# A change to a kernel

A Trainium2 kernel in raw Bass. Each change is traced through the code before it is run; then its result is given, and at the end why.

## The inputs

From the reference program:

~~~python
kernel_name = 'mk_adaln_d1_jaxref_r4_3fa73c'
~~~

The reference program's inputs, by name, type and shape:

~~~text
L0_attn_h_t: float32 [4, 1024, 256]
L0_attn_W_DQ: float32 [256, 32]
L0_attn_b_DQ: float32 [32]
L0_attn_W_UQ: float32 [32, 1024]
L0_attn_b_UQ: float32 [1024]
L0_attn_W_DKV: float32 [256, 32]
L0_attn_b_DKV: float32 [32]
L0_attn_W_UK: float32 [32, 1024]
L0_attn_b_UK: float32 [1024]
L0_attn_W_UV: float32 [32, 1024]
L0_attn_b_UV: float32 [1024]
L0_attn_W_QR: float32 [32, 256]
L0_attn_b_QR: float32 [256]
L0_attn_W_KR: float32 [256, 32]
L0_attn_b_KR: float32 [32]
L0_attn_W_O: float32 [1024, 256]
L0_attn_b_O: float32 [256]
L0_ffn_router_w: float32 [8, 256]
L0_ffn_w1: float32 [8, 256, 1024]
L0_ffn_b1: float32 [8, 1024]
L0_ffn_w2: float32 [8, 1024, 256]
L0_ffn_b2: float32 [8, 256]
L0_c: float32 [4, 256]
L0_wmod: float32 [256, 1536]
~~~

## The kernel

This version passes the check below. Parts that the changes do not touch are left out, as marked.

~~~python
from contextlib import ExitStack
import numpy as np
import concourse.bass as bass
from concourse import mybir
fp32 = mybir.dt.float32
fp16 = mybir.dt.float16
bf16 = mybir.dt.bfloat16
i32 = mybir.dt.int32
u32 = mybir.dt.uint32
ALU = mybir.AluOpType
ACT = mybir.ActivationFunctionType
AX = mybir.AxisListType
P = 128
B, S, D = 4, 1024, 256
# ... lines 15 to 32 left out
FIRST = 4
# ... lines 34 to 36 left out
def adaln_block(nc, h_t, W_DQ, b_DQ, W_UQ, b_UQ, W_DKV, b_DKV, W_UK, b_UK, W_UV, b_UV, W_QR, b_QR,
# ... lines 38 to 48 left out
    with ctx:
# ... lines 50 to 571 left out
        both = sb(two, "both", [P, ST, DC])
# ... lines 573 to 803 left out
        gates_out = [sem(f"gates_out{n}") for n in range(2)]
        rows_out = [sem(f"rows_out{b}") for b in range(B)]
        collected = sem("collected")
        xb_clear = sem("xb_clear")
        xb_in = [sem(f"xb_in{n}") for n in range(FIRST)]
# ... lines 809 to 812 left out
        def rows_of(e, s):
            nc.gpsimd.indirect_dma_start(
                out=xb[:, s, :], out_offset=None, in_=token_rows,
                in_offset=bass.IndirectOffsetOnAxis(ap=who(e, s), axis=0),
                bounds_check=N - 1, oob_is_err=False).then_inc(xb_in[s], 16)
        HS = 3 * ST
        HN = 4
        spare = sb(four, "spare", [P, 4, KD * F], fp16)
        gb_row = spare[:].rearrange("p w n -> p (w n)").bitcast(fp32).rearrange("p (a t d) -> p a t d", a=2, t=ST)
        three = ExitStack()
        stage = sb(three, "stage", [P, 2, KD, P])
        hs = sb(three, "hs", [P, HS, D])
        hn = sb(three, "hn", [P, HN, D])
        hsT = sb(three, "hsT", [P, 2, KD, P])
        st3 = sb(three, "st3", [P, NT, 6])
        mv3 = sb(three, "mv3", [P, NT, 2])
        var3 = sb(three, "var3", [P, NT])
        rstd3 = sb(three, "rstd3", [P, NT])
        nmr3 = sb(three, "nmr3", [P, NT])
        top = sb(three, "top", [P, ST])
        below = sb(three, "below", [P, ST, E])
        ex = sb(three, "ex", [P, ST, E])
        ranked = sb(three, "ranked", [P, ST, E])
        best = sb(three, "best", [P, ST])
        onehot = sb(three, "onehot", [P, ST, E], fp16)
        seen = sb(three, "seen", [P, E])
        earlier = sb(three, "earlier", [P, E], fp16)
        picked = sb(three, "picked", [P, ST, E])
        pos = sb(three, "pos", [P, ST])
        start_of = sb(three, "start_of", [P, ST])
        kept = sb(three, "kept", [P, ST])
        slot_f = sb(three, "slot_f", [P, ST])
        moved = sb(three, "moved", [P, ST])
        total = sb(three, "total", [P, ST])
        to_slot = sb(three, "to_slot", [P, ST], i32)
        block_at = sb(three, "block_at", [P, ST], i32)
        lane_at = sb(three, "lane_at", [P, ST])
        block_hot = sb(three, "block_hot", [P, ST, BLOCKS], fp16)
        token_hot = sb(three, "token_hot", [P, 2, ST, BLOCKS], fp16)
        lane_hot = sb(three, "lane_hot", [P, ST, P], fp16)
        oT_ps = [ps(three, f"oT_ps{n}", [P, KD, P]) for n in range(2)]
        a_ps = [ps(three, f"a_ps{n}", [P, HALF]) for n in range(2)]
        tr_ps = [ps(three, f"tr_ps{n}", [P, KD, P]) for n in range(2)]
        lp_ps = [ps(three, f"lp_ps{n}", [P, 3, ST, E]) for n in range(2)]
        table_f = sb(three, "table_f", [P, 2, BLOCKS])
        o_turned = sem("o_turned")
        staged = sem("staged")
        projected = sem("projected")
        x1_done = sem("x1_done")
        stat3 = sem("stat3")
        mean3 = sem("mean3")
        var3_done = sem("var3_done")
        rstd3_done = sem("rstd3_done")
        shift3_done = sem("shift3_done")
        normal3 = sem("normal3")
        scaled3 = sem("scaled3")
        modulated = sem("modulated")
        turned = sem("turned")
        turned_out = sem("turned_out")
        logits = sem("logits")
        exps3 = sem("exps3")
        mod_turned = sem("mod_turned")
        router_done = sem("router_done")
        route = sem("route")
        pos_ready = sem("pos_ready")
        tabled = sem("tabled")
        weighted = sem("weighted")
        NROUTE = 22
        R_BELOW, R_ONEHOT, R_TOTAL, R_GATE, R_TOKENS = 2, 5, 14, 16, 22
        GROUP = 4
        NG = NT // GROUP
        SCALE_LAG, TURN_LAG, WEIGHT_LAG = 6, 7, 22
        def rounds():
            for g in range(NG + 3):
                for j in range(GROUP):
                    yield g, j, GROUP * g + j
        def gates(sp, b):
            sp.wait_ge(weighted, (b + 1) * ST)
            sp.dma_start(tbuf_tiles[:, b * ST:(b + 1) * ST, D:2 * D], gb_row[:, b % 2, :, :]).then_inc(gates_out[b % 2], 16)
        def routed_at(g):
            return g // 2 - 2 if g % 2 == 0 and g >= 4 else None
        def tabled_at(g):
            return g // 2 - 2 if g % 2 == 1 and g >= 5 else None
        with nc.Block() as block:
            @block.sync
            def _(sp):
                sp.dma_start(w1f[:], w1_e[0]).then_inc(w1_in, 16)
                sp.dma_start(w2f[:], w2_e[0]).then_inc(w2_in, 16)
                for b in range(B):
                    tiles = slice(b * ST, (b + 1) * ST)
                    sp.wait_ge(x1_done, (b + 1) * ST)
                    sp.dma_start(out_tiles[:, tiles, :], x1[:, tiles, :]).then_inc(tokens_out, 16)
                    sp.dma_start(tbuf_tiles[:, tiles, 0:D], x1[:, tiles, :]).then_inc(tokens_out, 16)
                    if b >= 2:
                        gates(sp, b - 2)
                    sp.wait_ge(modulated, (b + 1) * ST)
                    sp.dma_start(token_tiles[:, tiles, :], hs[:, b * ST % HS:b * ST % HS + ST, :]).then_inc(rows_out[b], 16)
            @block.scalar
            def _(ac):
                def stage_heads(n):
                    ac.wait_ge(o_turned, n + 1)
                    if n >= 2:
                        ac.wait_ge(projected, n - 1)
                    nc.scalar.activation(stage[:, n % 2, :, :], oT_ps[n % 2][:], ACT.Copy).then_inc(staged, 1)
                def normalise(n):
                    ac.wait_ge(shift3_done, n // GROUP + 1)
                    if n >= HN:
                        ac.wait_ge(turned, n - HN + 1)
                        ac.wait_ge(scaled3, n - HN + 1)
                    nc.scalar.activation(hn[:, n % HN, :], x1[:, n, :], ACT.Identity, scale=rstd3[:, n:n + 1],
                                         bias=nmr3[:, n:n + 1]).then_inc(normal3, 1)
                def take_turned(n):
                    ac.wait_ge(turned, n + 1)
                    if n >= 2:
                        ac.wait_ge(logits, n - 1)
                    nc.scalar.activation(hsT[:, n % 2, :, :], tr_ps[n % 2][:], ACT.Copy).then_inc(turned_out, 1)
                def exponentials(b):
                    ac.wait_ge(route, b * NROUTE + R_BELOW)
                    if b:
                        ac.wait_ge(route, (b - 1) * NROUTE + R_TOTAL)
                    nc.scalar.activation(ex[:], below[:], ACT.Exp).then_inc(exps3, 1)
                def weight(n):
                    b = n // ST
                    ac.wait_ge(route, b * NROUTE + R_GATE)
                    if b >= 2:
                        ac.wait_ge(gates_out[b % 2], 16)
                    nc.scalar.activation(gb_row[:, b % 2, n % ST, :], mod[:, b, GB, :], ACT.Copy,
                                         scale=gate_of[:, n:n + 1]).then_inc(weighted, 1)
                stage_heads(0)
                for g, j, n in rounds():
                    if n + 1 < NT:
                        stage_heads(n + 1)
                    if 0 <= n - TURN_LAG - 1 < NT:
                        take_turned(n - TURN_LAG - 1)
                    if 0 <= n - SCALE_LAG < NT:
                        normalise(n - SCALE_LAG)
                    if j == 1 and routed_at(g) is not None:
                        exponentials(routed_at(g))
                    if n - WEIGHT_LAG >= 0:
                        weight(n - WEIGHT_LAG)
                for n in range(NT + 3 * GROUP - WEIGHT_LAG, NT):
                    weight(n)
            @block.gpsimd
            def _(pool):
# ... lines 957 to 969 left out
                for g, j, n in rounds():
                    if j == 0 and 0 < g <= NG:
                        power(g - 1)
                    if 0 <= n - SCALE_LAG < NT:
                        multiply(n - SCALE_LAG)
                    if 0 <= n - SCALE_LAG - 1 < NT:
                        add_shift(n - SCALE_LAG - 1)
            @block.vector
            def _(v):
# ... lines 979 to 1006 left out
                def choose(b):
                    lg_ps = lp_ps[b % 2][:, 0, :, :]
                    at = b * NROUTE
# ... lines 1010 to 1019 left out
                def mark(b):
                    at = b * NROUTE
# ... lines 1022 to 1029 left out
                def place(b):
                    at = b * NROUTE + 7
                    tiles = slice(b * ST, (b + 1) * ST)
                    v.wait_ge(pos_ready, b + 1)
                    V.tensor_tensor(picked[:], lp_ps[b % 2][:, 1, :, :], onehot[:], ALU.mult).then_inc(route, 1)
                    V.tensor_reduce(seen[:], onehot[:].rearrange("p t e -> p e t"), AX.X, ALU.add).then_inc(route, 1)
                    v.wait_ge(route, at + 1)
                    V.tensor_reduce(pos[:], picked[:], AX.X, ALU.add).then_inc(route, 1)
                    v.wait_ge(route, at + 2)
                    if b:
                        V.tensor_tensor(earlier[:], earlier[:], seen[:], ALU.add).then_inc(route, 1)
                    else:
                        V.tensor_copy(earlier[:], seen[:]).then_inc(route, 1)
                    v.wait_ge(route, at + 3)
                    V.tensor_scalar(kept[:], pos[:], float(CAP), None, ALU.is_le).then_inc(route, 1)
                    V.tensor_tensor(slot_f[:], pos[:], start_of[:], ALU.add).then_inc(route, 1)
                def place_rest(b):
                    at = b * NROUTE + 7
                    tiles = slice(b * ST, (b + 1) * ST)
                    v.wait_ge(exps3, b + 1)
                    V.tensor_reduce(total[:], ex[:], AX.X, ALU.add).then_inc(route, 1)
                    v.wait_ge(route, at + 6)
                    V.scalar_tensor_tensor(moved[:], slot_f[:], trash[:], kept[:], ALU.subtract, ALU.mult).then_inc(route, 1)
                    v.wait_ge(route, at + 7)
                    V.reciprocal(gate_of[:, tiles], total[:]).then_inc(route, 1)
                    v.wait_ge(route, at + 8)
                    V.tensor_scalar(to_slot[:], moved[:], trash[:], None, ALU.add).then_inc(route, 1)
                    v.wait_ge(route, at + 10)
                    V.tensor_single_scalar(block_at[:], to_slot[:], 7, ALU.logical_shift_right).then_inc(route, 1)
                    v.wait_ge(route, at + 11)
                    V.scalar_tensor_tensor(lane_at[:], block_at[:], -float(P), to_slot[:], ALU.mult, ALU.add).then_inc(route, 1)
                def blocks(b):
                    at = b * NROUTE + 7
                    tiles = slice(b * ST, (b + 1) * ST)
                    v.wait_ge(route, at + 11)
                    if b:
                        v.wait_ge(tabled, b)
                    V.tensor_tensor(block_hot[:], block_of[:].unsqueeze(1).broadcast_to([P, ST, BLOCKS]),
                                    block_at[:].unsqueeze(2).broadcast_to([P, ST, BLOCKS]), ALU.is_equal).then_inc(route, 1)
                    v.wait_ge(route, at + 13)
                    V.tensor_tensor(token_hot[:], block_hot[:].unsqueeze(1).broadcast_to([P, 2, ST, BLOCKS]),
                                    token_parts[:, :, tiles].unsqueeze(3).broadcast_to([P, 2, ST, BLOCKS]), ALU.mult).then_inc(route, 1)
                def lanes(b):
                    at = b * NROUTE + 7
                    v.wait_ge(route, at + 12)
                    V.tensor_tensor(lane_hot[:], lane_of[:].unsqueeze(1).broadcast_to([P, ST, P]),
                                    lane_at[:].unsqueeze(2).broadcast_to([P, ST, P]), ALU.is_equal).then_inc(route, 1)
                def collect(b):
                    found = lp_ps[b % 2][:, 2, :, :].rearrange("p t e -> p (t e)")[:, 0:BLOCKS]
                    v.wait_ge(tabled, b + 1)
                    if b == 0:
                        V.tensor_scalar(table_f[:, 0, :], found, float(N), None, ALU.add).then_inc(collected, 1)
                    else:
                        v.wait_ge(collected, b)
                        to = table_f[:, b % 2, :] if b < B - 1 else slot_token[:]
                        V.tensor_tensor(to, found, table_f[:, (b - 1) % 2, :], ALU.add).then_inc(collected, 1)
                for g, j, n in rounds():
                    if n < NT:
                        residual(n)
                    if n == 0:
                        router_of_batches()
                    if 0 < n <= NT:
                        moments(n - 1)
                    if j == 0 and 0 < g <= NG:
                        variances(g - 1)
                    if n < NT:
                        spread(n)
                    if j == 1 and 0 < g <= NG:
# ... lines 1098 to 1109 stand in the diff
                place(B - 1)
                place_rest(B - 1)
                blocks(B - 1)
                lanes(B - 1)
                collect(B - 1)
                V.tensor_copy(counts[:], lp_ps[(B - 1) % 2][:, 2, :, :].rearrange("p t e -> p (t e)")[:, BLOCKS:BLOCKS + E]).then_inc(collected, 1)
            @block.tensor
            def _(te):
                mm = nc.tensor.matmul
                def turn_heads(n):
                    if n >= 2:
                        te.wait_ge(staged, n - 1)
                    for k in range(KD):
                        last = nc.tensor.transpose(oT_ps[n % 2][:, k, :], o_n[:, n, k * P:(k + 1) * P], ident[:])
                    last.then_inc(o_turned, 1)
                def project(n):
                    te.wait_ge(staged, n + 1)
                    if n >= 2:
                        te.wait_ge(x1_done, n - 1)
                    for a in range(KD):
                        last = mm(a_ps[n % 2][:, 0:D], stage[:, n % 2, a, :], projb[:, n // ST, a, :], start=a == 0, stop=a == KD - 1)
                    last.then_inc(projected, 1)
                def turn(n):
                    te.wait_ge(normal3, n + 1)
                    if n >= 2:
                        te.wait_ge(turned_out, n - 1)
                    if n == 0:
                        te.wait_ge(router_done, 2)
                    for k in range(KD):
                        last = nc.tensor.transpose(tr_ps[n % 2][:, k, :], hn[:, n % HN, k * P:(k + 1) * P], ident[:])
                    last.then_inc(turned, 1)
                def route_logits(n):
# ... lines 1142 to 1149 stand in the diff
                               rwT[:, k, :].unsqueeze(1).broadcast_to([P, ST, E]), start=k == 0, stop=False)
                    for k in range(KD):
                        last = mm(lp_ps[b % 2][:, 0, t, :], hsT[:, n % 2, k, :], router_b[:, b, k, :], start=False,
                                  stop=t == ST - 1 and k == KD - 1)
                    last.then_inc(logits, 1)
                def positions(b):
                    te.wait_ge(route, b * NROUTE + R_ONEHOT)
                    pos_ps = lp_ps[b % 2][:, 1, :, :]
                    flat = pos_ps.rearrange("p t e -> p (t e)")
                    mm(flat, upto16[:], onehot[:].rearrange("p t e -> p (t e)"), start=True, stop=False)
                    if b:
                        mm(pos_ps, ones16[:], earlier[:].unsqueeze(1).broadcast_to([P, ST, E]), start=False, stop=False)
                    for t in range(ST - 1):
                        last = mm(pos_ps[:, t + 1:ST, :], ones16[:], onehot[:, t, :].unsqueeze(1).broadcast_to([P, ST - 1 - t, E]),
                                  start=False, stop=t == ST - 2)
                    last.then_inc(pos_ready, 1)
                def table(b):
                    te.wait_ge(route, b * NROUTE + R_TOKENS)
                    found = lp_ps[b % 2][:, 2, :, :].rearrange("p t e -> p (t e)")[:, 0:BLOCKS]
                    for t in range(ST):
                        for part in range(2):
                            last = mm(found, lane_hot[:, t, :], token_hot[:, part, t, :],
                                      start=t == 0 and part == 0, stop=t == ST - 1 and part == 1)
                    if b == B - 1:
                        last = mm(lp_ps[b % 2][:, 2, :, :].rearrange("p t e -> p (t e)")[:, BLOCKS:BLOCKS + E], ones16[:], earlier[:],
                                  start=True, stop=True)
                    last.then_inc(tabled, 1)
                turn_heads(0)
                turn_heads(1)
                te.wait_ge(mod_rows_in, 16 * B)
                nc.tensor.transpose(tr_ps[0][:, 0, 0:4 * B], mod_rows[:], ident[0:4 * B, 0:4 * B]).then_inc(mod_turned, 1)
                for g, j, n in rounds():
                    if n + 2 < NT:
# ... lines 1183 to 1196 stand in the diff
        TILES = E * FIRST
        ALL = TILES + EXTRA
        RINGS, PLACES = 4, 6
        WIDTH = FIRST * P
        b2w = sb(four, "b2w", [P, 2, D])
        xh = sb(four, "xh", [P, 2, KD, WIDTH], fp16)
        xl = sb(four, "xl", [P, 2, KD, WIDTH], fp16)
        xe = sb(four, "xe", [P, PLACES, D])
        tbx = sb(four, "tbx", [P, PLACES, 2 * D])
        b2h = sb(four, "b2h", [P, D], fp16)
        b2l = sb(four, "b2l", [P, D], fp16)
        xeh = sb(four, "xeh", [P, 2, KD, P], fp16)
        xel = sb(four, "xel", [P, 2, KD, P], fp16)
        act_f = sb(four, "act_f", [P, 3, HALF])
        act_h = sb(four, "act_h", [P, FT, WIDTH], fp16)
        act_l = sb(four, "act_l", [P, FT, WIDTH], fp16)
        aeh = sb(four, "aeh", [P, 2, 2, 4, P], fp16)
        ael = sb(four, "ael", [P, 2, 2, 4, P], fp16)
        tb = sb(four, "tb", [P, FIRST, 2 * D])
        yo = sb(four, "yo", [P, FIRST, D])
        b2x = sb(four, "b2x", [P, D])
        notbehind = sb(four, "notbehind", [P, LATE, LATE])
        inuse = sb(four, "inuse", [P, LATE])
        before = sb(four, "before", [P, LATE, LATE])
        rank = sb(four, "rank", [P, LATE])
        rank_of = sb(four, "rank_of", [P, LATE])
        hot = sb(four, "hot", [P, EXTRA, LATE])
        late_token = sb(four, "late_token", [P, LATE])
        by_tile = sb(four, "by_tile", [P, EXTRA, LATE])
        token_sum = sb(four, "token_sum", [P, EXTRA])
        row_sum = sb(four, "row_sum", [P, EXTRA])
        extra_token = sb(four, "extra_token", [P, EXTRA], u32)
        extra_row = sb(four, "extra_row", [P, EXTRA], u32)
        diagonal = sb(four, "diagonal", [P, EXTRA])
        own_base = sb(four, "own_base", [P, 1])
        own_expert = sb(four, "own_expert", [P, 1], u32)
        expert_hot = sb(four, "expert_hot", [P, EXTRA, E])
        b1_terms = sb(four, "b1_terms", [P, EXTRA, FT, E])
        b1_extra = sb(four, "b1_extra", [P, EXTRA, FT])
        xt_ps = [ps(four, f"xt_ps{n}", [P, HALF]) for n in range(2)]
        g_ps4 = [ps(four, f"g_ps{n}", [P, HALF]) for n in range(RINGS)]
        y_ps = [ps(four, f"y_ps{n}", [P, HALF]) for n in range(2)]
        b2_in = [sem(f"b2_in{n}") for n in range(2)]
        xe_in = [sem(f"xe_in{n}") for n in range(PLACES)]
        tbx_in = [sem(f"tbx_in{n}") for n in range(PLACES)]
        tbx_clear = sem("tbx_clear")
        b2_split = sem("b2_split")
        b2x_in = sem("b2x_in")
        xe_clear = sem("xe_clear")
        planned = sem("planned")
        stored = [sem(f"stored{n}") for n in range(2)]
        weights_in = [sem(f"weights_in{n}") for n in range(PLACES)]
        xt_ready = sem("xt_ready")
        xh_done = sem("xh_done")
        xl_done = sem("xl_done")
        up_ready = sem("up_ready")
        gelu_done = sem("gelu_done")
        act_high = sem("act_high")
        act_low = sem("act_low")
        y_ready = sem("y_ready")
        y_based = sem("y_based")
        y_gated = sem("y_gated")
        y_whole = sem("y_whole")
        gathered = [sem(f"gathered{s}") for s in range(FIRST)]
        returned = [sem(f"returned{s}") for s in range(FIRST)]
# ... lines 1262 to 1270 left out
        with nc.Block() as block:
            @block.sync
            def _(sp):
# ... lines 1274 to 1281 left out
                for s in range(FIRST):
                    sp.wait_ge(xb_in[s], 16)
# ... lines 1284 to 1299 left out
            def _(pool):
# ... lines 1301 to 1350 left out
                pool.wait_ge(collected, B)
# ... lines 1352 to 1359 left out
                for n in range(2):
                    pool.wait_ge(gates_out[n], 16 * B // 2)
# ... lines 1362 to 1383 left out
                        send(e * FIRST + s)
                    if e == E - 1:
                        weights(PLACES - 1)
                    if e + 1 < E:
                        for s in range(FIRST):
                            fetch((e + 1) * FIRST + s)
                for r in range(EXTRA):
                    if r + PLACES < EXTRA:
                        weights(r + PLACES)
                        extra_rows(r + PLACES)
                    send(TILES + r)
                    if r + PLACES < EXTRA:
                        extra_fetch(r + PLACES)
            @block.scalar
            def _(ac):
                def rows_high(e, k):
                    ac.wait_ge(xt_ready, KD * e + k + 1)
                    nc.scalar.activation(xh[:, e % 2, k, :], xt_ps[k][:, 0:WIDTH], ACT.Copy).then_inc(xh_done, 1)
                def extra_rows_high(r):
                    ac.wait_ge(xt_ready, KD * E + r + 1)
                    if r >= 2:
                        ac.wait_ge(up_ready, FT * E + 2 * (r - 1))
                    nc.scalar.activation(xeh[:, r % 2].rearrange("p k n -> p (k n)"), xt_ps[r % 2][:, 0:KD * P], ACT.Copy).then_inc(xh_done, 1)
                def gelu(e, f):
                    i = FT * e + f
                    ac.wait_ge(up_ready, i + 1)
                    if i >= 3:
                        ac.wait_ge(act_low, i - 2)
                        ac.wait_ge(act_high, i - 2)
                    nc.scalar.activation(act_f[:, i % 3, 0:WIDTH], g_ps4[i % RINGS][:, 0:WIDTH], ACT.Gelu, bias=b1T[:, e, f:f + 1]).then_inc(gelu_done, 1)
                def extra_gelu(r, half):
                    i = FT * E + 2 * r + half
                    if r == 0 and half == 0:
                        ac.wait_ge(planned, PLAN_ALL)
                    ac.wait_ge(up_ready, i + 1)
                    ac.wait_ge(act_low, i - 2)
                    ac.wait_ge(act_high, i - 2)
                    for n in range(4):
                        at = slice(n * P, (n + 1) * P)
                        last = nc.scalar.activation(act_f[:, i % 3, at], g_ps4[i % RINGS][:, at], ACT.Gelu,
                                                    bias=b1_extra[:, r, 4 * half + n:4 * half + n + 1])
                    last.then_inc(gelu_done, 1)
                def high(e, f):
                    i = FT * e + f
                    if e:
                        ac.wait_ge(y_ready, FIRST * e)
                    ac.wait_ge(gelu_done, i + 1)
                    nc.scalar.activation(act_h[:, f, :], act_f[:, i % 3, 0:WIDTH], ACT.Copy).then_inc(act_high, 1)
                def extra_high(r, half):
                    i = FT * E + 2 * r + half
                    if r >= 2:
                        ac.wait_ge(y_ready, TILES + r - 1)
                    ac.wait_ge(gelu_done, i + 1)
                    nc.scalar.activation(aeh[:, r % 2, half].rearrange("p f n -> p (f n)"), act_f[:, i % 3, :], ACT.Copy).then_inc(act_high, 1)
                def up_weights_high(e):
                    ac.wait_ge(w1_in, 16 * (e + 1))
                    if e >= 2:
                        ac.wait_ge(stored[e % 2], 16 * (e // 2))
                    nc.scalar.activation(split[:, e % 2, 0, :], w1f[:].rearrange("p k f -> p (k f)"), ACT.Copy).then_inc(w1_high, 1)
                def down_weights_high(e):
                    ac.wait_ge(w2_in, 16 * (e + 1))
                    if e >= 2:
                        ac.wait_ge(stored[e % 2], 16 * (e // 2))
                    nc.scalar.activation(split[:, e % 2, 2, :], w2f[:].rearrange("p f d -> p (f d)"), ACT.Copy).then_inc(w2_high, 1)
                up_weights_high(0)
# ... lines 1449 to 1456 stand in the diff
                        gelu(e, f)
                        high(e, f - 1)
                        if e == 0 and f == 4:
                            up_weights_high(1)
                    high(e, FT - 1)
                    if e + 1 < E:
                        for k in range(KD):
                            rows_high(e + 1, k)
                        down_weights_high(e + 1)
                    if e + 2 < E:
                        up_weights_high(e + 2)
                extra_rows_high(0)
                extra_rows_high(1)
                for r in range(EXTRA):
                    extra_gelu(r, 0)
                    extra_high(r, 0)
                    extra_gelu(r, 1)
                    extra_high(r, 1)
                    if r + 2 < EXTRA:
                        extra_rows_high(r + 2)
            @block.vector
            def _(v):
                V = nc.vector
                def plan():
                    V.tensor_single_scalar(notbehind[:], behind[:], 0, ALU.is_ge).then_inc(planned, 1)
                    V.tensor_tensor(inuse[:].rearrange("p (e i) -> p e i", e=E), counts[:].unsqueeze(2).broadcast_to([P, E, ET - FIRST]),
                                    threshold[:].rearrange("p (e i) -> p e i", e=E), ALU.is_gt).then_inc(planned, 1)
                    v.wait_ge(planned, 2)
                    V.tensor_tensor(before[:], notbehind[:], inuse[:].unsqueeze(1).broadcast_to([P, LATE, LATE]), ALU.mult).then_inc(planned, 1)
                    v.wait_ge(planned, 3)
                    V.tensor_reduce(rank[:], before[:], AX.X, ALU.add).then_inc(planned, 1)
                    v.wait_ge(planned, 4)
                    V.tensor_tensor(rank_of[:], rank[:], inuse[:], ALU.mult).then_inc(planned, 1)
                    v.wait_ge(planned, 5)
                    V.tensor_tensor(hot[:], rank_of[:].unsqueeze(1).broadcast_to([P, EXTRA, LATE]),
                                    ordinal[:].unsqueeze(2).broadcast_to([P, EXTRA, LATE]), ALU.is_equal).then_inc(planned, 1)
                    V.tensor_scalar(late_token[:].rearrange("p (e i) -> p e i", e=E),
                                    slot_token[:].rearrange("p (e s) -> p e s", e=E)[:, :, FIRST:ET], -float(N), None, ALU.add).then_inc(planned, 1)
                    v.wait_ge(planned, 7)
                    V.tensor_tensor(by_tile[:], hot[:], late_token[:].unsqueeze(1).broadcast_to([P, EXTRA, LATE]), ALU.mult).then_inc(planned, 1)
                    v.wait_ge(planned, 8)
                    V.tensor_reduce(token_sum[:], by_tile[:], AX.X, ALU.add).then_inc(planned, 1)
                    v.wait_ge(planned, 9)
                    V.tensor_scalar(extra_token[:], token_sum[:], float(N), None, ALU.add).then_inc(planned, 1)
                    V.tensor_tensor(by_tile[:], hot[:], row_base[:].unsqueeze(1).broadcast_to([P, EXTRA, LATE]), ALU.mult).then_inc(planned, 1)
                    v.wait_ge(planned, 11)
                    V.tensor_reduce(row_sum[:], by_tile[:], AX.X, ALU.add).then_inc(planned, 1)
                    v.wait_ge(planned, 12)
                    V.tensor_scalar(extra_row[:], row_sum[:], trash[:], -float(SLOTS), ALU.add, ALU.add).then_inc(planned, 1)
                    V.tensor_tensor(diagonal[:], row_sum[:], ident[:, 0:EXTRA], ALU.mult).then_inc(planned, 1)
                    v.wait_ge(planned, 14)
                    V.tensor_reduce(own_base[:], diagonal[:], AX.X, ALU.add).then_inc(planned, 1)
                    v.wait_ge(planned, 15)
# ... lines 1510 to 1515 stand in the diff
                    v.wait_ge(planned, 18)
                    V.tensor_reduce(b1_extra[:], b1_terms[:], AX.X, ALU.add).then_inc(planned, 1)
                def rows_low(e, k):
                    v.wait_ge(xh_done, KD * e + k + 1)
                    V.tensor_tensor(xl[:, e % 2, k, :], xt_ps[k][:, 0:WIDTH], xh[:, e % 2, k, :], ALU.subtract).then_inc(xl_done, 1)
                def extra_rows_low(r):
                    v.wait_ge(xh_done, KD * E + r + 1)
                    V.tensor_tensor(xel[:, r % 2].rearrange("p k n -> p (k n)"), xt_ps[r % 2][:, 0:KD * P],
                                    xeh[:, r % 2].rearrange("p k n -> p (k n)"), ALU.subtract).then_inc(xl_done, 1)
                def low(e, f):
                    i = FT * e + f
                    v.wait_ge(act_high, i + 1)
                    V.tensor_tensor(act_l[:, f, :], act_f[:, i % 3, 0:WIDTH], act_h[:, f, :], ALU.subtract).then_inc(act_low, 1)
                def extra_low(r, half):
                    i = FT * E + 2 * r + half
                    v.wait_ge(act_high, i + 1)
                    V.tensor_tensor(ael[:, r % 2, half].rearrange("p f n -> p (f n)"), act_f[:, i % 3, :],
                                    aeh[:, r % 2, half].rearrange("p f n -> p (f n)"), ALU.subtract).then_inc(act_low, 1)
                def up_weights_low(e):
                    v.wait_ge(w1_high, e + 1)
                    V.tensor_tensor(split[:, e % 2, 1, :], w1f[:].rearrange("p k f -> p (k f)"), split[:, e % 2, 0, :],
                                    ALU.subtract).then_inc(w1_low, 1)
                def down_weights_low(e):
                    v.wait_ge(w2_high, e + 1)
                    V.tensor_tensor(split[:, e % 2, 3, :], w2f[:].rearrange("p f d -> p (f d)"), split[:, e % 2, 2, :],
                                    ALU.subtract).then_inc(w2_low, 1)
                def base(e, s):
                    i = FIRST * e + s
                    if s == 0:
                        v.wait_ge(b2_in[e % 2], 16 * (e // 2 + 1))
                    if e:
                        v.wait_ge(returned[s], 16 * e)
                    v.wait_ge(y_ready, i + 1)
                    V.tensor_tensor(yo[:, s, :], y_ps[i % 2][:, 0:D], b2w[:, e % 2, :], ALU.add).then_inc(y_based, 1)
                def gate(e, s):
                    i = FIRST * e + s
                    v.wait_ge(gathered[s], 16 * (e + 1))
                    v.wait_ge(y_based, i + 1)
                    V.tensor_tensor(yo[:, s, :], yo[:, s, :], tb[:, s, D:2 * D], ALU.mult).then_inc(y_gated, 1)
                def extra_gate(r):
                    i = TILES + r
                    s = i % FIRST
                    v.wait_ge(tbx_in[r % PLACES], 16 * (r // PLACES + 1))
                    v.wait_ge(returned[s], 16 * (i // FIRST))
                    v.wait_ge(y_ready, i + 1)
                    V.tensor_tensor(yo[:, s, :], y_ps[i % 2][:, 0:D], tbx[:, r % PLACES, D:2 * D], ALU.mult).then_inc(y_gated, 1)
                def whole(i):
                    v.wait_ge(y_gated, i + 1)
                    kept_rows = tb[:, i % FIRST, 0:D] if i < TILES else tbx[:, (i - TILES) % PLACES, 0:D]
                    V.tensor_tensor(yo[:, i % FIRST, :], yo[:, i % FIRST, :], kept_rows, ALU.add).then_inc(y_whole, 1)
                def split_base():
                    v.wait_ge(b2x_in, 16)
                    V.tensor_copy(b2h[:], b2x[:]).then_inc(b2_split, 1)
                    v.wait_ge(b2_split, 1)
                    V.tensor_tensor(b2l[:], b2x[:], b2h[:], ALU.subtract).then_inc(b2_split, 1)
                up_weights_low(0)
                plan()
# ... lines 1573 to 1586 stand in the diff
                        rows_low(e + 1, 1)
                    else:
                        extra_rows_low(0)
                        extra_rows_low(1)
                    for s in range(FIRST):
                        base(e, s)
                        if s == 1 and e + 1 < E:
                            down_weights_low(e + 1)
                        gate(e, s)
                        whole(e * FIRST + s)
                for r in range(EXTRA):
                    extra_low(r, 0)
                    extra_low(r, 1)
                    if r + 2 < EXTRA:
                        extra_rows_low(r + 2)
                    if r:
                        extra_gate(r - 1)
                        whole(TILES + r - 1)
                extra_gate(EXTRA - 1)
                whole(ALL - 1)
            @block.tensor
            def _(te):
# ... lines 1609 to 1620 stand in the diff
                    te.wait_ge(xe_in[r % PLACES], 16 * (r // PLACES + 1))
                    te.wait_ge(xl_done, KD * E + r - 1)
                    for k in range(KD):
                        last = nc.tensor.transpose(xt_ps[r % 2][:, k * P:(k + 1) * P], xe[:, r % PLACES, k * P:(k + 1) * P], ident[:])
                    last.then_inc(xt_ready, 1)
                def up(e, f):
                    i = FT * e + f
                    w1h, w1l, w2h, w2l = parts_of(split[:, e % 2])
                    if f == 0:
                        te.wait_ge(xl_done, KD * (e + 1))
                        te.wait_ge(w1_low, e + 1)
                    if i >= RINGS:
                        te.wait_ge(gelu_done, i - RINGS + 1)
                    for w, x, c in ((w1h, xh, 0), (w1h, xl, 1), (w1l, xh, 2)):
                        for k in range(KD):
                            last = mm(g_ps4[i % RINGS][:, 0:WIDTH], w[:, k, f * P:(f + 1) * P], x[:, e % 2, k, :],
                                      start=c == 0 and k == 0, stop=c == 2 and k == KD - 1)
                    last.then_inc(up_ready, 1)
                def extra_up(r):
                    w1h, w1l, w2h, w2l = parts_of(extra_weights(r))
                    te.wait_ge(xl_done, KD * E + r + 1)
                    te.wait_ge(weights_in[r % PLACES], 16 * (r // PLACES + 1))
                    for f in range(FT):
                        i = FT * E + 2 * r + f // 4
                        if f % 4 == 0:
                            te.wait_ge(gelu_done, i - RINGS + 1)
                        for w, x, c in ((w1h, xeh, 0), (w1h, xel, 1), (w1l, xeh, 2)):
                            for k in range(KD):
                                last = mm(g_ps4[i % RINGS][:, f % 4 * P:(f % 4 + 1) * P], w[:, k, f * P:(f + 1) * P], x[:, r % 2, k, :],
                                          start=c == 0 and k == 0, stop=c == 2 and k == KD - 1)
                        if f % 4 == 3:
                            last.then_inc(up_ready, 1)
                def down(e, s):
                    i = FIRST * e + s
                    w1h, w1l, w2h, w2l = parts_of(split[:, e % 2])
                    if s == 0:
                        te.wait_ge(w2_low, e + 1)
                    if i >= 2:
                        te.wait_ge(y_based, i - 1)
                    for f in range(FT):
                        if s == 0:
                            te.wait_ge(act_low, FT * e + f + 1)
                        for x, w, c in ((act_h, w2h, 0), (act_h, w2l, 1), (act_l, w2h, 2)):
                            last = mm(y_ps[i % 2][:, 0:D], x[:, f, s * P:(s + 1) * P], w[:, f, :],
                                      start=c == 0 and f == 0, stop=c == 2 and f == FT - 1)
                    last.then_inc(y_ready, 1)
                def extra_down(r):
                    i = TILES + r
                    w1h, w1l, w2h, w2l = parts_of(extra_weights(r))
                    if r < 2:
                        te.wait_ge(y_based, i - 1)
                    else:
                        te.wait_ge(y_gated, i - 1)
                    if r == 0:
                        te.wait_ge(b2_split, 2)
                    row = ident16[0:LATE, r:r + 1].broadcast_to([LATE, P])
                    mm(y_ps[i % 2][:, 0:D], row, b2h[0:LATE, :], start=True, stop=False)
                    mm(y_ps[i % 2][:, 0:D], row, b2l[0:LATE, :], start=False, stop=False)
                    te.wait_ge(act_low, FT * E + 2 * r + 2)
                    for f in range(FT):
                        for x, w, c in ((aeh, w2h, 0), (aeh, w2l, 1), (ael, w2h, 2)):
                            last = mm(y_ps[i % 2][:, 0:D], x[:, r % 2, f // 4, f % 4, :], w[:, f, :],
                                      start=False, stop=c == 2 and f == FT - 1)
                    last.then_inc(y_ready, 1)
                for k in range(KD):
                    turn(0, k)
# ... lines 1687 to 1720 left out
~~~

## The check

Each version is built for the chip and then run in the instruction-level simulator with its race detector on. The run must end, and the outputs must be finite and agree with the reference within bounds. A version can fail by a data race, a semaphore race, a deadlock, NaN or inf, wrong values, a read of memory that it has not written, or a refusal by the build. The simulator fills memory that was never written with NaN and refuses most reads of bytes that still belong to an earlier tile. The race detector takes semaphore waits and drains, with what follows from them, as order. Queue order serves between TensorE's matmuls and transposes, except in the row-tile case below; on another engine it does not order a compute instruction's write after an earlier compute instruction's read, whatever the distance. It also counts as data races, when nothing orders them, two engines on one PSUM bank and 32-partition quadrant, reads included; two matmuls from different row tiles of one tiling mode into one bank and quadrant; and two Pool instructions in which different Q7 cores both read or both write the same 16 partitions, the cores being counted from each operand's start partition. A wait on an engine's compute instruction covers its earlier compute instructions. Most reads of SBUF or PSUM bytes last written under another tensor's name are refused, padding included.

## Change 1, to the kernel above

~~~diff
--- before.py
+++ after.py
@@ -1098,12 +1098,12 @@
                         shifts(g - 1)
                     b = routed_at(g)
                     if b is not None:
-                        if j == 0 and b:
-                            collect(b - 1)
                         if j == 1:
                             choose(b)
                         if j == 2:
                             mark(b)
+                            if b:
+                                collect(b - 1)
                     b = tabled_at(g)
                     if b is not None:
                         (place, place_rest, blocks, lanes)[j](b)
@@ -1142,8 +1142,7 @@
                     b, t = n // ST, n % ST
                     te.wait_ge(turned_out, n + 1)
                     if t == 0 and b >= 2:
-                        te.wait_ge(route, (b - 1) * NROUTE)
-                        te.wait_ge(collected, b - 1)
+                        te.wait_ge(route, (b - 2) * NROUTE + R_BELOW)
                     if t == 0:
                         for k in range(KD):
                             mm(lp_ps[b % 2][:, 0, :, :], shift_cols[:, b, k:k + 1].broadcast_to([P, P]),
@@ -1183,14 +1182,14 @@
                         turn_heads(n + 2)
                     if n < NT:
                         project(n)
+                    if j == 1 and routed_at(g):
+                        table(routed_at(g) - 1)
                     if 0 <= n - TURN_LAG - 2 < NT:
                         route_logits(n - TURN_LAG - 2)
                     if 0 <= n - TURN_LAG < NT:
                         turn(n - TURN_LAG)
                     if j == 3 and routed_at(g) is not None:
                         positions(routed_at(g))
-                    if j == 0 and routed_at(g):
-                        table(routed_at(g) - 1)
                 table(B - 1)
         three.close()
         latents.close()
@@ -1449,8 +1448,6 @@
                 down_weights_high(0)
                 for k in range(KD):
                     rows_high(0, k)
-                for n in range(2):
-                    ac.wait_ge(gates_out[n], 16 * B // 2)
                 for e in range(E):
                     gelu(e, 0)
                     for f in range(1, FT):
@@ -1510,6 +1507,7 @@
                     V.tensor_scalar(own_expert[:], own_base[:], 1.0 / P, None, ALU.mult).then_inc(planned, 1)
                     of = hot[:].rearrange("p r (e i) -> p r e i", e=E)
                     V.tensor_reduce(expert_hot[:], of, AX.X, ALU.add).then_inc(planned, 1)
+                def plan_offsets():
                     v.wait_ge(planned, 17)
                     V.tensor_tensor(b1_terms[:], b1T.rearrange("p e f -> p f e").unsqueeze(1).broadcast_to([P, EXTRA, FT, E]),
                                     expert_hot[:].unsqueeze(2).broadcast_to([P, EXTRA, FT, E]), ALU.mult).then_inc(planned, 1)
@@ -1573,14 +1571,13 @@
                 for k in range(KD):
                     rows_low(0, k)
                 down_weights_low(0)
-                for n in range(2):
-                    v.wait_ge(gates_out[n], 16 * B // 2)
                 for e in range(E):
                     for f in range(FT):
                         low(e, f)
                         if f == (1 if e else 4) and e + 1 < E:
                             up_weights_low(e + 1)
                     if e == 2:
+                        plan_offsets()
                         split_base()
                     if e + 1 < E:
                         rows_low(e + 1, 0)
@@ -1609,12 +1606,11 @@
                 mm = nc.tensor.matmul
                 def turn(e, k):
                     i = KD * e + k
-                    if k == 0:
-                        for s in range(FIRST):
-                            te.wait_ge(xb_in[s], 16 * (e + 1))
                     if i >= 2:
                         te.wait_ge(xl_done, i - 1)
                     for s in range(FIRST):
+                        if k == 0:
+                            te.wait_ge(xb_in[s], 16 * (e + 1))
                         last = nc.tensor.transpose(xt_ps[k][:, s * P:(s + 1) * P], xb[:, s, k * P:(k + 1) * P], ident[:])
                     last.then_inc(xt_ready, 1)
                 def extra_turn(r):
~~~

### Trace

1. Hunks in order.
 - Vector: `collect(b - 1)` moves from `j == 0` to after `mark(b)` at `j == 2`. It touches `lp_ps`, `table_f`, `collected`.
 - `route_logits`: the waits on `route >= (b-1)*NROUTE` and `collected >= b-1` go, and `route >= (b-2)*NROUTE + R_BELOW` comes.
 - TensorE: `table(routed_at(g) - 1)` moves from the end of the `j == 0` round to `j == 1`, ahead of `route_logits`.
 - ScalarE and Vector, last stage: the `gates_out` waits go.
 - Vector: `plan` is cut, and its tail `plan_offsets` runs at `e == 2`.
 - TensorE `turn(e, k)`: the `xb_in` waits go inside the `s` loop.

2. Constants for the round numbers. B=4, ST=1024/128=8, NT=32, GROUP=4, NG=8, and n = 4g+j. `routed_at` gives g=4,6,8,10 → b=0,1,2,3. `tabled_at` gives g=5,7,9 → 0,1,2. `route_logits(m)` is issued at n=m+9, because TURN_LAG+2=9. Batch 2 therefore starts at n=25 and batch 3 at n=33. `table(0)` is now at n=25, `table(1)` at n=33 and `table(2)` at n=41. `collect(0)` is now at Vector n=26, `collect(1)` at n=34 and `collect(2)` at n=42.

3. PSUM layout. The stage has eight tiles, two each of `oT_ps`, `a_ps`, `tr_ps` and `lp_ps`, for eight banks. `lp_ps[n]` is [P, 3, ST, E]: part 0 logits, part 1 positions, part 2 table. The matmul outputs cover all 128 partitions. The parts are small and share one tile, so all four quadrants of that bank are shared by logits writes and `collect` reads. The Trainium skill's PSUM page says TensorE writing and VectorE reading one bank and quadrant collide even at disjoint columns.

4. Are the older Vector reads of `lp_ps[0]` finished before batch 2's logits? At n=25 TensorE issues `table(0)`, which waits `route >= 22`. That covers `choose(0)`, `mark(0)` and `place(0)` (`picked`, count 8). `route_logits(16)` follows on the same queue. The weaker wait of `route >= 2` is harmless for parts 0 and 1; `table(0)` supplies the stronger one.

5. Does the logits group's `start` flag harm the table sums? `table(0)` is issued before `route_logits(16)`, and matmuls complete in program order. `start=True` clears written bits and leaves data, and part 2 receives no further matmul until `table(2)` at n=41. The values of `found` survive.

6. Is `collect(0)` ordered against batch 2's logits? It reads `lp_ps[0][:, 2, ...]` after `v.wait_ge(tabled, 1)`, which only puts it after `table(0)`. Order against m=16 may come from elsewhere: at Vector n=26 `residual(26)` comes first. Its body is left out, but it consumes `project(26)`, which TensorE issues after `route_logits(16)`. If it waits `projected >= 27`, m=16 is finished before the read.

7. Then m=17. TensorE issues it at n=26, after `project(26)`, writing `lp_ps[0][:, 0, 1, :]`. Its waits:
 - `te.wait_ge(turned_out, 18)`: ScalarE `take_turned(17)`, issued at its n=25 before `exponentials(1)`. Nothing earlier on ScalarE waits on `collected` or on route 27.
 - the wait in `route_logits` applies only at `t == 0`.
 - `project(26)` waits `x1_done >= 25`, that is `residual(24)`, before `collect(0)`.
 So m=17 does not follow `collect(0)`.

8. Can the reverse hold, with `collect(0)` after m=17? The Vector instructions before it at n=26 are `residual(26)`, `moments(25)`, `spread(26)` and `mark(1)`. `choose(1)` needs batch 1's logits, count 16. `project(27)` is issued at TensorE n=27, and `residual(27)` comes after `collect(0)`. The bodies of `mark` and `spread` are left out, but the printed dataflow of `mark(1)` concerns batch 1, and no need for `logits >= 18` appears.

9. Further writes. m=18 at n=27 waits `turned_out >= 19`, ScalarE `take_turned(18)` at n=26, after `exponentials(1)`, which needs `route >= 24`. That is `choose(1)`, still before `collect(0)`. `positions(1)`, issued later in that round, waits `route >= 27`, which is within `mark(1)` and does not cover `collect(0)`. m=19 at n=28 passes `project(28)`, whose `x1_done >= 27` is `residual(26)`, again before the read. Only `project(29)`, with `x1_done >= 28`, covers `collect(0)`. So m=17, 18 and 19 are unordered with a Vector read of `lp_ps[0]`.

10. Middle and last trips. Batch 3: `table(1)` at n=33, m=24 at n=33, `collect(1)` at Vector n=34, and m=25 onward in `lp_ps[1]`. By then `residual` and `project` have ended (n >= 32), so even the ordering of m=24 from step 6 is missing. For `collect(2)` at n=42 the logits are over (m=31 at n=40) and `positions(3)` uses `lp_ps[1]`, so no clash there.

11. Does the new order deadlock? `table(0)` needs `lanes(0)` at Vector n=23. `choose(1)` at n=25 needs m=15, issued at n=24. `collect(0)` needs `table(0)`, which needs only route 22. `blocks(1)` at n=30 waits `tabled >= 1`. No cycle shows.

12. Removed `gates_out` waits. They guard `gb_row`, which lies in `spare` of scope `four`, as do the new buffers such as `act_f`, so those do not overlap it. Pool keeps its own `gates_out` waits ahead of its later transfers. In the last stage the printed lines show no ScalarE or Vector write to `spare`.

13. `plan_offsets`: `planned` reaches 17 in `plan`, then 18 and 19 at e=2. `extra_gelu(0,0)` waits PLAN_ALL after all main experts, later than e=2. Pool's waits on `planned` are left out. In `turn`, each `xb_in[s]` wait precedes the first transpose that reads `xb[:, s]`, and k=1 follows on the same queue. This closes.

14. Weighing. Values would most likely remain right, since parts 0 and 2 are disjoint columns. Dropping `collected >= b-1` leaves Vector's `collect(b-2)` reading the bank that TensorE is filling with batch b's logits, with no semaphore path either way. The detector counts this pair whatever the timing, so a data race on the PSUM bank is the forecast.

Verdict before the run: it fails with a data race (chance of passing: 8 in 100).

### Result

The version failed with a data race.

~~~text
PsumBankConflict: PSUM bank conflict (core 0): DVE READ(lp_ps0) and the earlier PE WRITE(lp_ps0) both use PSUM bank 6, partitions 0-31, and nothing orders them: the earlier instruction is PE instruction #5405 and engine DVE is only synchronized with PE instructions through #5395.
Prior Instruction I-12675 :  PE Matmult out=[dt.float32@lp_ps0_set+16:[[192, 128], [1, 8]]] in=[dt.float32@router_b_set+40:[[64, 128], [1, 8]], dt.float32@hsT_set+128:[[512, 128], [1, 128]]] start_tensor_calc=False stop_tensor_calc=False tile_size=(128, 128) tile_position=(0, 0)  update:S[logits]++1
Current Instruction I-12135 : DVE TensorScalarPtr wait:S[tabled]>=1 out=[dt.float32@table_f_set:[[96, 128], [1, 48]]] in=[dt.float32@lp_ps0_set+128:[[192, 128], [1, 48]], 4096] op0=AluOpType.add reverse0=False op1=AluOpType.bypass reverse1=False apply_transpose=False is_tensor_scalar_addr=False is_scalar_tensor_tensor=False is_tensor_tensor_scan=False negate_second_output=False  update:S[collected]++1
~~~

## Trying a fix

Step 9 found it: the write at `lp_ps0+16` is t=2, m=18, and DVE's `collect(0)` reads `lp_ps0+128`, bank 6. `route_logits` needs the `collected` wait again; `collect` must then move to `j == 1`, since `residual(26)` likely needs the later `project(26)`.

~~~diff
--- before.py
+++ after.py
@@ -1100,9 +1100,9 @@
                     if b is not None:
                         if j == 1:
+                            if b:
+                                collect(b - 1)
                             choose(b)
                         if j == 2:
                             mark(b)
-                            if b:
-                                collect(b - 1)
                     b = tabled_at(g)
                     if b is not None:
@@ -1144,4 +1144,5 @@
                     if t == 0 and b >= 2:
                         te.wait_ge(route, (b - 2) * NROUTE + R_BELOW)
+                        te.wait_ge(collected, b - 1)
                     if t == 0:
                         for k in range(KD):
~~~

At n=25 TensorE issues `project(25)`, `table(0)`, then waits `collected >= 1` before m=16; Vector reaches `collect(0)` after `residual(25)`, which needs nothing later. At n=33 `table(1)` and `collect(1)` pair the same way before m=24. So every logits write follows the read of its bank. The risk is a deadlock through left-out waits in `shifts` or `spread`, or a fault hidden behind the dropped `gates_out` waits. Both look small. Chance of passing: 86 in 100.

The patched version passed the check.

The run confirms that the restored wait orders the pair and that no cycle forms; the patched version was not run on a chip. It cures the fault. TensorE now waits for `collect` before m=16 and m=24, giving up that overlap, and `collect` no longer follows `mark`. The kept `route` wait adds no order. "`residual(25)`, which needs nothing later" guesses at a left-out body. No hunk is proven alone.

## Why change 1 failed

The deciding rule stands in the check and on the Trainium skill's PSUM page: two engines on one bank and quadrant need an order, even at disjoint columns. Before the change `te.wait_ge(collected, b - 1)` gave it, and its replacement waits for `route >= (b - 2) * NROUTE + R_BELOW`, a count that Vector reaches before that `collect`, so the wait does not cover it. A chip is exposed too: by that page overlapping accesses raise `PSUM_COLLISION` and colliding reads mostly return wrong data. Actual overlap was not run.

The trace in hindsight. The forecast was right, by the real cause. Steps 7 and 9 decided it.

Steps 6 and 8 rested on left-out bodies (`residual`, `spread`, `mark`). The message supports them: Vector is synchronized through #5395, ten short of #5405. Counting back two instructions each for m=18, `project(27)`, `turn_heads(29)`, `turn(19)` and m=17 lands likely on the end of `project(26)`.

Step 10's second conflict, `collect(1)` against batch 3 in `lp_ps[1]`, is the same missing wait. The patched version closes it with `collected >= 2`. It keeps the hunks on `gates_out`, `plan_offsets` and `xb_in` and passes, so in the simulator none of them brings a fault there.

To carry over. When a change weakens a wait before matmuls that reuse a PSUM bank, list every access that another engine makes to that bank in the same quadrants, and find an order by semaphores or drains between each access and each new write. At disjoint columns either may come first, but an order must exist. Then check that the restored wait forms no cycle with the reader's place in its own queue.
